# A change to a kernel

A Trainium2 kernel in Tile for eight cores. Each change is traced through the code before it is run; then its result is given, and at the end why.

## The inputs

From the reference program:

~~~python
kernel_name = 'mk_flamingo_gated_d2_seqx_r4_94df68'
~~~

The reference program's inputs, by name, type and shape, before any split over the cores:

~~~text
x: bfloat16 [8, 512, 256]
ctx_1024: bfloat16 [8, 512, 256]
g_xattn: bfloat16 [2]
g_ffn: bfloat16 [2]
L0_xattn_Wq: bfloat16 [256, 256]
L0_xattn_Wk: bfloat16 [256, 256]
L0_xattn_Wv: bfloat16 [256, 256]
L0_ffn_router_weight: bfloat16 [64, 256]
L0_ffn_expert_bias: bfloat16 [64]
L0_ffn_w1: bfloat16 [64, 256, 128]
L0_ffn_w2: bfloat16 [64, 128, 256]
L0_ffn_sw1: bfloat16 [512, 256]
L0_ffn_sw2: bfloat16 [256, 512]
L1_xattn_Wq: bfloat16 [256, 256]
L1_xattn_bq: bfloat16 [256]
L1_xattn_Wk: bfloat16 [256, 256]
L1_xattn_bk: bfloat16 [256]
L1_xattn_Wv: bfloat16 [256, 256]
L1_xattn_bv: bfloat16 [256]
L1_xattn_Wo: bfloat16 [256, 256]
L1_ffn_Wg: bfloat16 [8, 256]
L1_ffn_W1: bfloat16 [8, 704, 256]
L1_ffn_W2: bfloat16 [8, 256, 704]
L1_ffn_W3: bfloat16 [8, 704, 256]
~~~

## The kernel

This version passes the check below.

~~~python
from contextlib import ExitStack
import concourse.bass as bass
from concourse import mybir
F32 = mybir.dt.float32
BF = mybir.dt.bfloat16
HF = mybir.dt.float16
ALU = mybir.AluOpType
ACT = mybir.ActivationFunctionType
AX = mybir.AxisListType
GROUPS = [list(range(8))]
NT = 4
CAP = 96
def input_shard_spec():
    c8 = ("core_a", "core_b", "hbm")
    return {
        "x": (c8, None, None),
        "ctx_1024": (c8, None, None),
        "L1_ffn_W1": (c8, None, None),
        "L1_ffn_W2": (c8, None, None),
        "L1_ffn_W3": (c8, None, None),
    }
def kernel(tc, ins, outs):
    nc = tc.nc
    out = outs[0]
    ins = {k: v[:] for k, v in ins.items()}
    V, S, G, PE = nc.vector, nc.scalar, nc.gpsimd, nc.tensor
    pid = nc.vector.partition_id()
    with (
        tc.sbuf_pool(name="const", bufs=1) as cp,
        tc.sbuf_pool(name="work", bufs=2) as wp,
        tc.psum_pool(name="ps", bufs=2) as pp,
        tc.psum_pool(name="acc", bufs=4) as ap_,
        ExitStack() as late,
    ):
        def ps(shape=None, dt=F32):
            t = pp.tile([128, 2, 512], F32, name="ps", tag="ps")
            return t
        def acc():
            return ap_.tile([128, 512], F32, name="acc", tag="acc")
        def acc1():
            return ap_.tile([128, 1, 512], F32, name="acc", tag="acc")
        moe0 = ExitStack()
        mp = moe0.enter_context(tc.sbuf_pool(name="moe0", bufs=1, side="right"))
        pre = ExitStack()
        rp = pre.enter_context(tc.sbuf_pool(name="pre", bufs=1, side="right"))
        xb = cp.tile([128, NT, 256], BF, name="xb")
        nc.sync.dma_start(out=xb[:], in_=ins["x"][0].rearrange("(i p) d -> p i d", p=128))
        cb = cp.tile([128, NT, 256], BF, name="cb")
        nc.scalar.dma_start(out=cb[:], in_=ins["ctx_1024"][0].rearrange("(i p) d -> p i d", p=128))
        def load_k(name):
            t = cp.tile([128, 2, 256], BF, name=name)
            nc.sync.dma_start(out=t[:], in_=ins[name].rearrange("(p k) e -> p k e", k=2))
            return t
        def load_n(name, eng):
            t = cp.tile([128, 2, 256], BF, name=name)
            eng.dma_start(out=t[:], in_=ins[name].rearrange("(t p) e -> p t e", p=128))
            return t
        wk0 = load_k("L0_xattn_Wk")
        wq0 = load_k("L0_xattn_Wq")
        wv0 = load_k("L0_xattn_Wv")
        gx = cp.tile([128, 4], F32, name="gx")
        gb = cp.tile([128, 4], BF, name="gb")
        nc.scalar.dma_start(out=gb[:, 0:2], in_=ins["g_xattn"].unsqueeze(0).to_broadcast([128, 2]))
        nc.scalar.dma_start(out=gb[:, 2:4], in_=ins["g_ffn"].unsqueeze(0).to_broadcast([128, 2]))
        w1e = rp.tile([128, 6, 256], BF, name="w1e")
        w3e = rp.tile([128, 6, 256], BF, name="w3e")
        for t, nm in ((w1e, "L1_ffn_W1"), (w3e, "L1_ffn_W3")):
            nc.scalar.dma_start(out=t[:, 0:5, :], in_=ins[nm][0, 0:640, :].rearrange("(t p) d -> p t d", p=128))
            nc.scalar.dma_start(out=t[0:64, 5, :], in_=ins[nm][0, 640:704, :])
        w2e = rp.tile([128, 2, 704], BF, name="w2e")
        nc.scalar.dma_start(out=w2e[:], in_=ins["L1_ffn_W2"][0].rearrange("(t p) h -> p t h", p=128))
        rw = cp.tile([64, 256], BF, name="rw")
        nc.sync.dma_start(out=rw[:], in_=ins["L0_ffn_router_weight"])
        ebias = cp.tile([128, 64], BF, name="ebias")
        nc.sync.dma_start(out=ebias[:], in_=ins["L0_ffn_expert_bias"].unsqueeze(0).to_broadcast([128, 64]))
        sw1 = mp.tile([128, 4, 256], BF, name="sw1")
        nc.sync.dma_start(out=sw1[:], in_=ins["L0_ffn_sw1"].rearrange("(t p) d -> p t d", p=128))
        sw2 = mp.tile([128, 2, 512], BF, name="sw2")
        nc.sync.dma_start(out=sw2[:], in_=ins["L0_ffn_sw2"].rearrange("(t p) f -> p t f", p=128))
        wq1 = load_n("L1_xattn_Wq", nc.scalar)
        wk1 = load_n("L1_xattn_Wk", nc.scalar)
        wv1 = load_n("L1_xattn_Wv", nc.scalar)
        wo1 = load_n("L1_xattn_Wo", nc.scalar)
        wg1 = cp.tile([8, 256], BF, name="wg1")
        nc.scalar.dma_start(out=wg1[:], in_=ins["L1_ffn_Wg"])
        bqp = cp.tile([128, 4], BF, name="bqp")
        bkp = cp.tile([128, 4], BF, name="bkp")
        G.memset(bqp[:], 0.0)
        G.memset(bkp[:], 0.0)
        for j in range(4):
            G.memset(bkp[32 * j:32 * j + 1, :], 1.0)
        with nc.allow_non_contiguous_dma("small bias"):
            for j in range(4):
                for t, nm in ((bqp, "L1_xattn_bq"), (bkp, "L1_xattn_bk")):
                    nc.sync.dma_start(
                        out=t[32 * j + 1:32 * j + 17, :],
                        in_=ins[nm].rearrange("(t j m) -> j m t", j=4, m=16)[j],
                    )
        bvb = cp.tile([128, 256], BF, name="bvb")
        nc.sync.dma_start(out=bvb[:], in_=ins["L1_xattn_bv"].unsqueeze(0).to_broadcast([128, 256]))
        def load_chunk(c):
            s = slice(8 * c, 8 * c + 8)
            w1c = mp.tile([128, 8, 2, 128], BF, name="w1c", tag="w1c", bufs=4)
            w2c = mp.tile([128, 8, 256], BF, name="w2c", tag="w2c", bufs=4)
            nc.sync.dma_start(out=w1c[:], in_=ins["L0_ffn_w1"][s].rearrange("e (p k) f -> p e k f", k=2))
            nc.sync.dma_start(out=w2c[:], in_=ins["L0_ffn_w2"][s].rearrange("e f h -> f e h"))
            return w1c, w2c
        identf = cp.tile([128, 128], F32, name="identf")
        G.memset(identf[:], 1.0)
        G.affine_select(identf[:], identf[:], pattern=[[-1, 128]], compare_op=ALU.is_equal, fill=0.0, base=0, channel_multiplier=1)
        ident = cp.tile([128, 128], BF, name="ident")
        V.tensor_copy(ident[:], identf[:])
        identh = cp.tile([128, 128], HF, name="identh")
        V.tensor_copy(identh[:], identf[:])
        cmask = cp.tile([128, 128], F32, name="cmask")
        G.memset(cmask[:], 0.0)
        G.affine_select(cmask[:], cmask[:], pattern=[[-1, 128]], compare_op=ALU.is_ge, fill=-1e30, base=0, channel_multiplier=1)
        upper = cp.tile([128, 128], BF, name="upper")
        G.memset(upper[:], 1.0)
        G.affine_select(upper[:], upper[:], pattern=[[1, 128]], compare_op=ALU.is_gt, fill=0.0, base=0, channel_multiplier=-1)
        onesb = cp.tile([128, 128], BF, name="onesb")
        G.memset(onesb[:], 1.0)
        before = cp.tile([128, 8, 8], F32, name="before")
        G.memset(before[:], 1.0)
        G.affine_select(before[:], before[:], pattern=[[1, 8], [-1, 8]], compare_op=ALU.is_gt, fill=0.0, base=0, channel_multiplier=0)
        mhalf = cp.tile([128, NT], F32, name="mhalf")
        G.memset(mhalf[:], -0.5)
        S.activation(gx[:], gb[:], ACT.Tanh)
        def transpose_to(dst, src, m, k=128, dt=BF, eng=None):
            p = ps()
            if dt == BF:
                pv = p[:].bitcast(BF) if hasattr(p[:], "bitcast") else p[:]
                pv = pv.rearrange("p a b -> p (a b)")[0:m, 0:k]
                PE.transpose(pv, src, ident[0:k, 0:k])
            else:
                pv = p[:].rearrange("p a b -> p (a b)")[0:m, 0:k]
                PE.transpose(pv, src, identf[0:k, 0:k])
            (eng or V).tensor_copy(dst, pv) if eng is not S else S.copy(dst, pv)
        def ps_bf(p):
            return p[:].rearrange("p a b -> p (a b)").bitcast(BF)
        ctxT = cp.tile([128, 2, 512], BF, name="ctxT")
        for k in range(2):
            p = acc1()
            pv = ps_bf(p)
            for i in range(NT):
                PE.transpose(pv[:, i * 128:(i + 1) * 128], cb[:, i, k::2], ident[:])
            V.tensor_copy(ctxT[:, k, :], pv[:, 0:512])
        wpk = rp.tile([128, 4352], BF, name="wpk")
        G.memset(wpk[:, 2816 + 5 * 256:], 0.0)
        wall = cp.tile([128, 8, 4352], BF, name="wall")
        for m, src in enumerate((w1e, w3e)):
            for k in range(2):
                p = acc1()
                pv = ps_bf(p)
                for t in range(6):
                    r = 128 if t < 5 else 64
                    PE.transpose(pv[:, t * 128:t * 128 + r], src[0:r, t, k::2], ident[0:r, 0:r])
                S.copy(wpk[:, m * 1408 + k * 704:m * 1408 + (k + 1) * 704], pv[:, 0:704])
        for t in range(6):
            r = 128 if t < 5 else 64
            p = acc1()
            pv = ps_bf(p)
            for dt_ in range(2):
                PE.transpose(pv[0:r, dt_ * 128:(dt_ + 1) * 128], w2e[:, dt_, t * 128:t * 128 + r], ident[:])
            S.copy(wpk[0:r, 2816 + t * 256:2816 + (t + 1) * 256], pv[0:r, 0:256])
        with tc.collective(replica_groups=GROUPS, shared_outs=[wall[:]], sems=1, stream="w") as cc:
            inc = cc.remote_dma_broadcast_einops(wall[:], wpk[:], remote_sem=cc.sems[0], repeat="R p f -> S p R f")
            cc.wait_inc(cc.sems[0], inc, acquire=[wall[:]])
        xr = cp.tile([128, NT, 256], F32, name="xr")
        V.tensor_copy(xr[:], xb[:])
        def layernorm():
            xn = wp.tile([128, NT, 256], F32, name="xn", tag="xn", bufs=1)
            mv = wp.tile([128, NT, 2], F32, name="mv", tag="mv")
            rs = wp.tile([128, NT], F32, name="rs", tag="rs")
            st = wp.tile([128, NT, 6], F32, name="st", tag="st")
            for i in range(NT):
                V.bn_stats(st[:, i, :], xr[:, i, :])
                V.bn_aggr(mv[:, i, :], st[:, i, :])
            V.tensor_scalar(rs[:], mv[:, :, 1], 1e-5, None, op0=ALU.add)
            G.tensor_tensor(rs[:], rs[:], mhalf[:], op=ALU.pow)
            for i in range(NT):
                V.tensor_scalar(xn[:, i, :], xr[:, i, :], mv[:, i, 0:1], rs[:, i:i + 1], op0=ALU.subtract, op1=ALU.mult)
            return xn
        def ln_transposed(name, lo=False, pool=cp):
            xn = layernorm()
            hi = pool.tile([128, 2, 512], HF, name=name)
            low = pool.tile([128, 2, 512], HF, name=name + "l") if lo else None
            for k in range(2):
                p = acc1()
                pf = p[:, 0, :]
                for i in range(NT):
                    PE.transpose(pf[:, i * 128:(i + 1) * 128], xn[:, i, k::2], identf[:])
                S.copy(hi[:, k, :], pf)
                if lo:
                    V.tensor_tensor(low[:, k, :], pf, hi[:, k, :], op=ALU.subtract)
            return hi, low
        kT = rp.tile([128, 2, 512], HF, name="kT0")
        for e in range(2):
            p = acc1()
            for k in range(2):
                PE.matmul(p[:, 0, :], wk0[:, k, e * 128:(e + 1) * 128], ctxT[:, k, :], start=k == 0, stop=k == 1)
            S.copy(kT[:, e, :], p[:, 0, :])
        v0 = rp.tile([128, NT, 256], HF, name="v0")
        for i in range(NT):
            p = acc1()
            for k in range(2):
                PE.matmul(p[:, 0, 0:256], ctxT[:, k, i * 128:(i + 1) * 128], wv0[:, k, :], start=k == 0, stop=k == 1)
            V.tensor_copy(v0[:, i, :], p[:, 0, 0:256])
        xT, _ = ln_transposed("xT0")
        qT = rp.tile([128, 2, 512], HF, name="qT0")
        for e in range(2):
            p = acc1()
            for k in range(2):
                PE.matmul(p[:, 0, :], wq0[:, k, e * 128:(e + 1) * 128], xT[:, k, :], start=k == 0, stop=k == 1)
            S.copy(qT[:, e, :], p[:, 0, :])
        for i in range(NT):
            n = (i + 1) * 128
            p = ps()
            sc = p[:, 0, 0:n]
            for e in range(2):
                PE.matmul(sc, qT[:, e, i * 128:n], kT[:, e, 0:n], start=e == 0, stop=e == 1)
            V.tensor_tensor(p[:, 0, n - 128:n], p[:, 0, n - 128:n], cmask[:], op=ALU.add)
            nm = wp.tile([128, 1], F32, name="nm", tag="nm")
            V.reduce_max(nm[:], sc, axis=AX.X)
            V.tensor_scalar(nm[:], nm[:], -0.0625, None, op0=ALU.mult)
            pr = wp.tile([128, 512], HF, name="pr", tag="pr")
            rsum = wp.tile([128, 1], F32, name="rsum", tag="rsum")
            S.activation(pr[:, 0:n], sc, ACT.Exp, bias=nm[:], scale=0.0625, accum_out=rsum[:])
            pt = acc1()
            ptv = ps_bf(pt).bitcast(HF)
            for j in range(i + 1):
                PE.transpose(ptv[:, j * 128:(j + 1) * 128], pr[:, j * 128:(j + 1) * 128], identh[:])
            pT = wp.tile([128, 512], HF, name="pT", tag="pT")
            V.tensor_copy(pT[:, 0:n], ptv[:, 0:n])
            o = acc()
            for j in range(i + 1):
                PE.matmul(o[:, 0:256], pT[:, j * 128:(j + 1) * 128], v0[:, j, :], start=j == 0, stop=j == i)
            rg = wp.tile([128, 1], F32, name="rg", tag="rg")
            V.reciprocal(rg[:], rsum[:])
            V.tensor_tensor(rg[:], rg[:], gx[:, 0:1], op=ALU.mult)
            V.scalar_tensor_tensor(xr[:, i, :], o[:, 0:256], rg[:], xr[:, i, :], op0=ALU.mult, op1=ALU.add)
        pre.close()
        gp = moe0.enter_context(tc.sbuf_pool(name="gate", bufs=1, side="right", reuse_waits="tile"))
        def transposed_weight(name, src, pad_cols):
            n = 512 if pad_cols else 256
            t = cp.tile([128, 2, n], BF, name=name)
            if pad_cols:
                G.memset(t[:], 0.0)
            for k in range(2):
                p = acc1()
                pv = ps_bf(p)
                for r in range(2):
                    PE.transpose(pv[:, r * 128:(r + 1) * 128], src[:, r, k::2], ident[:])
                if pad_cols:
                    dst = t[:, k, :].rearrange("p (h m) -> p h m", m=32)[:, :, 1:17]
                    V.tensor_copy(dst, pv[:, 0:256].rearrange("p (h m) -> p h m", m=16))
                else:
                    V.tensor_copy(t[:, k, :], pv[:, 0:256])
            return t
        def small_T(name, src, n):
            t = cp.tile([128, 2, n], BF, name=name)
            p = acc1()
            pv = ps_bf(p)
            for k in range(2):
                PE.transpose(pv[:, k * n:(k + 1) * n], src[:, k::2], ident[0:n, 0:n])
            V.tensor_copy(t[:], pv[:, 0:2 * n].rearrange("p (k n) -> p k n", k=2))
            return t
        rwT = small_T("rwT", rw, 64)
        wgT = small_T("wgT", wg1, 8)
        sw1T = cp.tile([128, 2, 512], BF, name="sw1T")
        for k in range(2):
            p = acc1()
            pv = ps_bf(p)
            for t in range(4):
                PE.transpose(pv[:, t * 128:(t + 1) * 128], sw1[:, t, k::2], ident[:])
            V.tensor_copy(sw1T[:, k, :], pv[:, 0:512])
        sw2T = cp.tile([128, 4, 256], BF, name="sw2T")
        for f in range(4):
            p = acc1()
            pv = ps_bf(p)
            for r in range(2):
                PE.transpose(pv[:, r * 128:(r + 1) * 128], sw2[:, r, f * 128:(f + 1) * 128], ident[:])
            V.tensor_copy(sw2T[:, f, :], pv[:, 0:256])
        hT, hTl = ln_transposed("xT1", lo=True)
        cw = cp.tile([128, NT, 64], F32, name="cw")
        sel = cp.tile([128, NT, 64], BF, name="sel")
        for i in range(NT):
            p = acc1()
            lg = p[:, 0, 0:64]
            q = 0
            for a in (hT, hTl):
                for k in range(2):
                    PE.matmul(lg, a[:, k, i * 128:(i + 1) * 128], rwT[:, k, :], start=q == 0, stop=q == 3)
                    q += 1
            sg = wp.tile([128, 64], F32, name="sg", tag="sg")
            S.activation(sg[:], lg, ACT.Sigmoid)
            sb = wp.tile([128, 64], F32, name="sb", tag="sb")
            V.tensor_tensor(sb[:], sg[:], ebias[:], op=ALU.add)
            m8 = wp.tile([128, 8], F32, name="m8", tag="m8")
            V.max(m8[:], sb[:])
            V.tensor_scalar(sel[:, i, :], sb[:], m8[:, 5:6], None, op0=ALU.is_ge)
            tot = wp.tile([128, 1], F32, name="tot", tag="tot")
            V.scalar_tensor_tensor(cw[:, i, :], sb[:], m8[:, 5:6], sg[:], op0=ALU.is_ge, op1=ALU.mult, accum_out=tot[:])
            V.tensor_scalar(tot[:], tot[:], 1e-20, None, op0=ALU.add)
            V.reciprocal(tot[:], tot[:])
            V.tensor_scalar(cw[:, i, :], cw[:, i, :], tot[:], None, op0=ALU.mult)
        cnt = cp.tile([128, 64], F32, name="cnt")
        p = acc1()
        for i in range(NT):
            PE.matmul(p[:, 0, 0:64], onesb[:], sel[:, i, :], start=i == 0, stop=i == NT - 1)
        V.tensor_copy(cnt[:], p[:, 0, 0:64])
        cnts = mp.tile([128, 8, 64], F32, name="cnts")
        with tc.collective(replica_groups=GROUPS, shared_outs=[cnts[:]], sems=1, stream="c") as cc:
            inc = cc.remote_dma_broadcast_einops(cnts[:], cnt[:], remote_sem=cc.sems[0], repeat="R p f -> S p R f")
            cc.wait_inc(cc.sems[0], inc, acquire=[cnts[:]])
        wqT = transposed_weight("wqT", wq1, True)
        wkT = transposed_weight("wkT", wk1, True)
        wvT = transposed_weight("wvT", wv1, False)
        wop = cp.tile([128, 2, 16, 32], BF, name="wop")
        G.memset(wop[:], 0.0)
        V.tensor_copy(wop[:, :, :, 0:16], wo1[:].rearrange("p t (h m) -> p t h m", m=16))
        woT = cp.tile([128, 4, 256], BF, name="woT")
        for t in range(4):
            p = acc1()
            pv = ps_bf(p)
            for r in range(2):
                PE.transpose(pv[:, r * 128:(r + 1) * 128], wop[:, r, 4 * t:4 * t + 4, :].rearrange("p h m -> p (h m)"), ident[:])
            V.tensor_copy(woT[:, t, :], pv[:, 0:256])
        k1T = cp.tile([128, 4, 512], HF, name="k1T")
        for t in range(4):
            p = acc1()
            for k in range(2):
                PE.matmul(p[:, 0, :], wkT[:, k, t * 128:(t + 1) * 128], ctxT[:, k, :], start=k == 0, stop=k == 1)
            V.tensor_scalar(k1T[:, t, :], p[:, 0, :], bkp[:, t:t + 1], None, op0=ALU.add)
        va = cp.tile([128, NT, 16, 32], HF, name="va")
        G.memset(va[:], 0.0)
        for i in range(NT):
            p = acc1()
            for k in range(2):
                PE.matmul(p[:, 0, 0:256], ctxT[:, k, i * 128:(i + 1) * 128], wvT[:, k, :], start=k == 0, stop=k == 1)
            V.tensor_tensor(va[:, i, :, 0:16], p[:, 0, 0:256].rearrange("p (h m) -> p h m", m=16), bvb[:].rearrange("p (h m) -> p h m", m=16), op=ALU.add)
        bef = cp.tile([128, 8, 1], F32, name="bef")
        V.tensor_copy(bef[:], before[:, bass.ds(pid, 1), :].rearrange("p a r -> p r a"))
        prod = mp.tile([128, 8, 64], F32, name="prod")
        V.tensor_tensor(prod[:], cnts[:], bef[:].to_broadcast([128, 8, 64]), op=ALU.mult)
        room = cp.tile([128, 64], F32, name="room")
        V.tensor_reduce(room[:], prod[:].rearrange("p r e -> p e r"), axis=AX.X, op=ALU.add)
        V.tensor_scalar(room[:], room[:], -1.0, float(CAP), op0=ALU.mult, op1=ALU.add)
        cwT = cp.tile([64, 512], HF, name="cwT")
        pT_ = ps()
        for i in range(NT):
            p = acc1()
            for j in range(i + 1):
                PE.matmul(p[:, 0, 0:64], upper[:] if j == i else onesb[:], sel[:, j, :], start=j == 0, stop=j == i)
            ok = wp.tile([128, 64], F32, name="ok", tag="ok")
            V.tensor_tensor(ok[:], p[:, 0, 0:64], room[:], op=ALU.is_lt)
            V.tensor_tensor(cw[:, i, :], cw[:, i, :], ok[:], op=ALU.mult)
            PE.transpose(pT_[0:64, 0, i * 128:(i + 1) * 128], cw[:, i, :], identf[:])
        V.tensor_copy(cwT[:], pT_[0:64, 0, :])
        cwd = nc.dram_tensor("cwd", [64, 512], HF, kind="Internal")[:]
        nc.sync.dma_start(out=cwd[:, :], in_=cwT[:])
        accs = [acc() for _ in range(NT)]
        hs = mp.tile([128, 4, 512], HF, name="hs")
        for f2 in range(2):
            p = ps()
            for a in range(2):
                f = 2 * f2 + a
                for k in range(2):
                    PE.matmul(p[:, a, :], sw1T[:, k, f * 128:(f + 1) * 128], hT[:, k, :], start=k == 0, stop=k == 1)
            S.activation(hs[:, 2 * f2:2 * f2 + 2, :], p[:], ACT.Gelu_apprx_tanh)
        for i in range(NT):
            for f in range(4):
                PE.matmul(accs[i][:, 0:256], hs[:, f, i * 128:(i + 1) * 128], sw2T[:, f, :], start=f == 0, stop=False)
        for e2 in range(32):
            if e2 % 4 == 0:
                w1c, w2c = load_chunk(e2 // 4)
                gt = gp.tile([128, 8, 512], HF, name="gt", tag="gt", bufs=2)
                nc.sync.dma_start(out=gt[:], in_=cwd[8 * (e2 // 4):8 * (e2 // 4) + 8, :].unsqueeze(0).to_broadcast([128, 8, 512]))
            p = ps()
            for a in range(2):
                for k in range(2):
                    PE.matmul(p[:, a, :], w1c[:, 2 * (e2 % 4) + a, k, :], hT[:, k, :], start=k == 0, stop=k == 1)
            hm = wp.tile([128, 2, 512], HF, name="hm", tag="hm")
            S.activation(hm[:], p[:], ACT.Gelu_apprx_tanh)
            hg = wp.tile([128, 2, 512], HF, name="hg", tag="hg")
            V.tensor_tensor(hg[:], hm[:], gt[:, 2 * (e2 % 4):2 * (e2 % 4) + 2, :], op=ALU.mult)
            for a in range(2):
                for i in range(NT):
                    PE.matmul(accs[i][:, 0:256], hg[:, a, i * 128:(i + 1) * 128], w2c[:, 2 * (e2 % 4) + a, :], start=False, stop=e2 == 31 and a == 1)
        for i in range(NT):
            V.scalar_tensor_tensor(xr[:, i, :], accs[i][:, 0:256], gx[:, 2:3], xr[:, i, :], op0=ALU.mult, op1=ALU.add)
        moe0.close()
        lp = late.enter_context(tc.sbuf_pool(name="late", bufs=1, side="right", reuse_waits="tile"))
        aT, _ = ln_transposed("xT2", pool=lp)
        q1T = lp.tile([128, 4, 512], HF, name="q1T")
        for t in range(4):
            p = ps()
            for k in range(2):
                PE.matmul(p[:, 0, :], wqT[:, k, t * 128:(t + 1) * 128], aT[:, k, :], start=k == 0, stop=k == 1)
            V.tensor_scalar(q1T[:, t, :], p[:, 0, :], bqp[:, t:t + 1], 0.25, op0=ALU.add, op1=ALU.mult)
        oT = lp.tile([128, 4, 512], HF, name="oT")
        lim = lp.tile([128, 4, 2], F32, name="lim")
        def attention():
            def scores(t, kt, a):
                p = ps()
                for b in range(2):
                    j = 2 * a + b
                    PE.matmul(p[:, b, :], k1T[32 * j:32 * j + 32, t, kt * 128:(kt + 1) * 128], q1T[32 * j:32 * j + 32, t, :], start=True, stop=True, tile_position=(32 * j, 0))
                return p
            def weigh(O, L, t, kt, e):
                for j in range(4):
                    PE.matmul(O[32 * j:32 * j + 32, :], va[:, kt, 4 * t + j, :], e[:, j, :], start=kt == 0, stop=kt == NT - 1, tile_position=(0, 32 * j))
                for j in range(4):
                    PE.matmul(L[32 * j:32 * j + 32, :], onesb[:, 0:32], e[:, j, :], start=kt == 0, stop=kt == NT - 1, tile_position=(0, 32 * j))
                if kt == NT - 1:
                    V.tensor_reduce(lim[:, t, 0:1], L[:], axis=AX.X, op=ALU.min)
                    V.tensor_reduce(lim[:, t, 1:2], L[:], axis=AX.X, op=ALU.max)
                    rl = lp.tile([128, 512], F32, name="rl", tag="rl", bufs=2)
                    for hf in range(2):
                        cs = slice(256 * hf, 256 * hf + 256)
                        V.reciprocal(rl[:, cs], L[:, cs])
                        V.tensor_tensor(oT[:, t, cs], O[:, cs], rl[:, cs], op=ALU.mult)
            todo = []
            for t in range(4):
                O = acc()
                L = acc()
                for kt in range(NT):
                    e = lp.tile([128, 4, 512], BF, name="pe", tag="pe", bufs=3)
                    for a in range(2):
                        p = scores(t, kt, a)
                        S.activation(e[:, 2 * a:2 * a + 2, :], p[:], ACT.Exp)
                    todo.append((O, L, t, kt, e))
                    if len(todo) > 1:
                        weigh(*todo.pop(0))
            weigh(*todo.pop(0))
        attention()
        okv = lp.tile([128, 4, 2], F32, name="okv")
        V.tensor_scalar(okv[:, :, 0], lim[:, :, 0], 1e-25, None, op0=ALU.is_ge)
        V.tensor_scalar(okv[:, :, 1], lim[:, :, 1], 1e30, None, op0=ALU.is_le)
        oks = lp.tile([128, 1], F32, name="oks")
        V.tensor_reduce(oks[:], okv[:].rearrange("p a b -> p (a b)"), axis=AX.X, op=ALU.add)
        okb = lp.tile([128, 1], BF, name="okb")
        V.tensor_copy(okb[:], oks[:])
        p = acc1()
        PE.matmul(p[0:1, 0, 0:1], okb[:], onesb[:, 0:1], start=True, stop=True)
        oki = lp.tile([1, 1], mybir.dt.int32, name="oki")
        V.tensor_copy(oki[:], p[0:1, 0, 0:1])
        okr = nc.values_load(oki[0:1, 0:1], min_val=0, max_val=1024)
        with tc.If(okr < 1024):
            for t in range(4):
                for i in range(NT):
                    nmx = lp.tile([128, 4, 32], F32, name="nmx", tag="nmx", bufs=2)
                    V.memset(nmx[:], 0.0)
                    for a in range(2):
                        p = ps()
                        for b in range(2):
                            j = 2 * a + b
                            PE.matmul(p[:, b, :], q1T[32 * j:32 * j + 32, t, i * 128:(i + 1) * 128], k1T[32 * j:32 * j + 32, t, :], start=True, stop=True, tile_position=(32 * j, 0))
                        V.tensor_reduce(nmx[:, 2 * a:2 * a + 2, 0], p[:], axis=AX.X, op=ALU.max)
                    V.tensor_scalar(nmx[:, :, 0], nmx[:, :, 0], -1.0, None, op0=ALU.mult)
                    p = acc1()
                    PE.transpose(p[:, 0, 0:128], nmx[:].rearrange("p a b -> p (a b)"), identf[:])
                    V.tensor_tensor(q1T[:, t, i * 128:(i + 1) * 128], q1T[:, t, i * 128:(i + 1) * 128], p[:, 0, 0:128], op=ALU.add)
            attention()
        for i in range(NT):
            o = acc()
            for t in range(4):
                PE.matmul(o[:, 0:256], oT[:, t, i * 128:(i + 1) * 128], woT[:, t, :], start=t == 0, stop=t == 3)
            V.scalar_tensor_tensor(xr[:, i, :], o[:, 0:256], gx[:, 1:2], xr[:, i, :], op0=ALU.mult, op1=ALU.add)
        fT, fTl = ln_transposed("xT3", lo=True, pool=lp)
        cg = lp.tile([128, NT, 8], F32, name="cg")
        for i in range(NT):
            p = ps()
            lg = p[:, 0, 0:8]
            q = 0
            for a in (fT, fTl):
                for k in range(2):
                    PE.matmul(lg, a[:, k, i * 128:(i + 1) * 128], wgT[:, k, :], start=q == 0, stop=q == 3)
                    q += 1
            m8 = wp.tile([128, 8], F32, name="m8b", tag="m8")
            lgs = wp.tile([128, 8], F32, name="lgs", tag="lgs")
            V.tensor_copy(lgs[:], lg)
            V.max(m8[:], lgs[:])
            nm = wp.tile([128, 1], F32, name="nm1", tag="nm")
            V.tensor_scalar(nm[:], m8[:, 0:1], -1.0, None, op0=ALU.mult)
            sm = wp.tile([128, 1], F32, name="sm", tag="rsum")
            ex = wp.tile([128, 8], F32, name="ex", tag="ex")
            S.activation(ex[:], lgs[:], ACT.Exp, bias=nm[:], accum_out=sm[:])
            V.reciprocal(sm[:], sm[:])
            V.tensor_scalar(ex[:], ex[:], sm[:], None, op0=ALU.mult)
            tot = wp.tile([128, 1], F32, name="tot1", tag="tot")
            V.scalar_tensor_tensor(cg[:, i, :], lgs[:], m8[:, 1:2], ex[:], op0=ALU.is_ge, op1=ALU.mult, accum_out=tot[:])
            V.tensor_scalar(tot[:], tot[:], 1e-20, None, op0=ALU.add)
            V.reciprocal(tot[:], tot[:])
            V.tensor_tensor(tot[:], tot[:], gx[:, 3:4], op=ALU.mult)
            V.tensor_scalar(cg[:, i, :], cg[:, i, :], tot[:], None, op0=ALU.mult)
        for e in range(8):
            hgs = lp.tile([128, 6, 512], BF, name="hgs", tag="hgs", bufs=2)
            for t in range(6):
                r = 128 if t < 5 else 64
                p = ps()
                for m in range(2):
                    for k in range(2):
                        c0 = m * 1408 + k * 704 + t * 128
                        PE.matmul(p[0:r, m, :], wall[:, e, c0:c0 + r], fT[:, k, :], start=k == 0, stop=k == 1)
                s1 = lp.tile([128, 512], BF, name="s1", tag="s1", bufs=2)
                S.activation(s1[0:r, :], p[0:r, 0, :], ACT.Silu)
                V.tensor_tensor(hgs[0:r, t, :], s1[0:r, :], p[0:r, 1, :], op=ALU.mult)
            for i in range(NT):
                y = acc()
                for t in range(6):
                    r = 128 if t < 5 else 64
                    PE.matmul(y[:, 0:256], hgs[0:r, t, i * 128:(i + 1) * 128], wall[0:r, e, 2816 + t * 256:2816 + (t + 1) * 256], start=t == 0, stop=t == 5)
                V.scalar_tensor_tensor(xr[:, i, :], y[:, 0:256], cg[:, i, e:e + 1], xr[:, i, :], op0=ALU.mult, op1=ALU.add)
        xo = lp.tile([128, NT, 256], BF, name="xo")
        every = [lp.tile([128, 8, 256], BF, name=f"every{i}") for i in range(NT)]
        with tc.collective(replica_groups=GROUPS, shared_outs=[t[:] for t in every], sems=NT, stream="o") as cc:
            incs = []
            for i in range(NT):
                V.tensor_copy(xo[:, i, :], xr[:, i, :])
                incs.append(cc.remote_dma_broadcast_einops(every[i][:], xo[:, i, :], remote_sem=cc.sems[i], repeat="R p f -> S p R f"))
            for i in range(NT):
                cc.wait_inc(cc.sems[i], incs[i], acquire=[every[i][:]])
        for i in range(NT):
            (nc.sync if i % 2 else nc.scalar).dma_start(out=out[:, i * 128:(i + 1) * 128, :].rearrange("r p d -> p r d"), in_=every[i][:])
~~~

## The check

Each version is built for the chip and then run in the instruction-level simulator with its race detector on. The run must end, and the outputs must be finite and agree with the reference within bounds. A version can fail by a data race, a semaphore race, a deadlock, NaN or inf, wrong values, a read of memory that it has not written, or a refusal by the build. The simulator fills memory that was never written with NaN and refuses most reads of bytes that still belong to an earlier tile. Tile gives a tile its slot at its first write; tiles of one tag take their slots in the order in which the code first writes them, while other ready work may be reordered; a deadlock over slots is found when the kernel is built.

## Change 1, to the kernel above

~~~diff
--- before.py
+++ after.py
@@ -1,12 +1,14 @@
 from contextlib import ExitStack
 import concourse.bass as bass
-from concourse import mybir
+from concourse import dve_ops, mybir
 F32 = mybir.dt.float32
 BF = mybir.dt.bfloat16
 HF = mybir.dt.float16
 ALU = mybir.AluOpType
 ACT = mybir.ActivationFunctionType
 AX = mybir.AxisListType
+I32 = mybir.dt.int32
+ET = mybir.EngineType
 GROUPS = [list(range(8))]
 NT = 4
 CAP = 96
@@ -123,6 +125,8 @@
         before = cp.tile([128, 8, 8], F32, name="before")
         G.memset(before[:], 1.0)
         G.affine_select(before[:], before[:], pattern=[[1, 8], [-1, 8]], compare_op=ALU.is_gt, fill=0.0, base=0, channel_multiplier=0)
+        low3 = cp.tile([128, NT, 8], I32, name="low3")
+        G.iota(low3[:], pattern=[[0, NT], [-1, 8]], base=7, channel_multiplier=0)
         mhalf = cp.tile([128, NT], F32, name="mhalf")
         G.memset(mhalf[:], -0.5)
         S.activation(gx[:], gb[:], ACT.Tanh)
@@ -157,12 +161,12 @@
                     PE.transpose(pv[:, t * 128:t * 128 + r], src[0:r, t, k::2], ident[0:r, 0:r])
                 S.copy(wpk[:, m * 1408 + k * 704:m * 1408 + (k + 1) * 704], pv[:, 0:704])
         for t in range(6):
-            r = 128 if t < 5 else 64
+            h0, r0 = (t * 128, 0) if t < 5 else (576, 64)
             p = acc1()
             pv = ps_bf(p)
             for dt_ in range(2):
-                PE.transpose(pv[0:r, dt_ * 128:(dt_ + 1) * 128], w2e[:, dt_, t * 128:t * 128 + r], ident[:])
-            S.copy(wpk[0:r, 2816 + t * 256:2816 + (t + 1) * 256], pv[0:r, 0:256])
+                PE.transpose(pv[:, dt_ * 128:(dt_ + 1) * 128], w2e[:, dt_, h0:h0 + 128], ident[:])
+            S.copy(wpk[r0:, 2816 + t * 256:2816 + (t + 1) * 256], pv[r0:, 0:256])
         with tc.collective(replica_groups=GROUPS, shared_outs=[wall[:]], sems=1, stream="w") as cc:
             inc = cc.remote_dma_broadcast_einops(wall[:], wpk[:], remote_sem=cc.sems[0], repeat="R p f -> S p R f")
             cc.wait_inc(cc.sems[0], inc, acquire=[wall[:]])
@@ -181,8 +185,10 @@
             for i in range(NT):
                 V.tensor_scalar(xn[:, i, :], xr[:, i, :], mv[:, i, 0:1], rs[:, i:i + 1], op0=ALU.subtract, op1=ALU.mult)
             return xn
-        def ln_transposed(name, lo=False, pool=cp):
+        def ln_transposed(name, lo=False, pool=cp, rows=None):
             xn = layernorm()
+            if rows is not None:
+                S.copy(rows[:], xn[:])
             hi = pool.tile([128, 2, 512], HF, name=name)
             low = pool.tile([128, 2, 512], HF, name=name + "l") if lo else None
             for k in range(2):
@@ -390,7 +396,8 @@
         for i in range(NT):
             V.scalar_tensor_tensor(xr[:, i, :], accs[i][:, 0:256], gx[:, 2:3], xr[:, i, :], op0=ALU.mult, op1=ALU.add)
         moe0.close()
-        lp = late.enter_context(tc.sbuf_pool(name="late", bufs=1, side="right", reuse_waits="tile"))
+        attn = ExitStack()
+        lp = attn.enter_context(tc.sbuf_pool(name="attn", bufs=1, side="right", reuse_waits="tile"))
         aT, _ = ln_transposed("xT2", pool=lp)
         q1T = lp.tile([128, 4, 512], HF, name="q1T")
         for t in range(4):
@@ -467,59 +474,165 @@
             for t in range(4):
                 PE.matmul(o[:, 0:256], oT[:, t, i * 128:(i + 1) * 128], woT[:, t, :], start=t == 0, stop=t == 3)
             V.scalar_tensor_tensor(xr[:, i, :], o[:, 0:256], gx[:, 1:2], xr[:, i, :], op0=ALU.mult, op1=ALU.add)
-        fT, fTl = ln_transposed("xT3", lo=True, pool=lp)
-        cg = lp.tile([128, NT, 8], F32, name="cg")
-        for i in range(NT):
-            p = ps()
-            lg = p[:, 0, 0:8]
+        attn.close()
+        lp = late.enter_context(tc.sbuf_pool(name="late", bufs=1, side="right", reuse_waits="tile"))
+        slot_id = lp.tile([128, 1024], HF, name="slot_id")
+        G.iota(slot_id[:], pattern=[[1, 1024]], base=0, channel_multiplier=0, allow_small_or_imprecise_dtypes=True)
+        xgT = lp.tile([128, 2, 1536], BF, name="xgT")
+        G.memset(xgT[:, :, 1024:], 0.0)
+        yT = lp.tile([128, 2, 1536], BF, name="yT")
+        xn3 = lp.tile([128, NT, 256], HF, name="xn3")
+        fT, fTl = ln_transposed("xT3", lo=True, pool=lp, rows=xn3)
+        lgs = lp.tile([128, NT, 8], F32, name="lgs")
+        p = acc1()
+        for i in range(NT):
             q = 0
             for a in (fT, fTl):
                 for k in range(2):
-                    PE.matmul(lg, a[:, k, i * 128:(i + 1) * 128], wgT[:, k, :], start=q == 0, stop=q == 3)
+                    PE.matmul(p[:, 0, 8 * i:8 * i + 8], a[:, k, i * 128:(i + 1) * 128], wgT[:, k, :], start=q == 0, stop=q == 3)
                     q += 1
-            m8 = wp.tile([128, 8], F32, name="m8b", tag="m8")
-            lgs = wp.tile([128, 8], F32, name="lgs", tag="lgs")
-            V.tensor_copy(lgs[:], lg)
-            V.max(m8[:], lgs[:])
-            nm = wp.tile([128, 1], F32, name="nm1", tag="nm")
-            V.tensor_scalar(nm[:], m8[:, 0:1], -1.0, None, op0=ALU.mult)
-            sm = wp.tile([128, 1], F32, name="sm", tag="rsum")
-            ex = wp.tile([128, 8], F32, name="ex", tag="ex")
-            S.activation(ex[:], lgs[:], ACT.Exp, bias=nm[:], accum_out=sm[:])
-            V.reciprocal(sm[:], sm[:])
-            V.tensor_scalar(ex[:], ex[:], sm[:], None, op0=ALU.mult)
-            tot = wp.tile([128, 1], F32, name="tot1", tag="tot")
-            V.scalar_tensor_tensor(cg[:, i, :], lgs[:], m8[:, 1:2], ex[:], op0=ALU.is_ge, op1=ALU.mult, accum_out=tot[:])
-            V.tensor_scalar(tot[:], tot[:], 1e-20, None, op0=ALU.add)
-            V.reciprocal(tot[:], tot[:])
-            V.tensor_tensor(tot[:], tot[:], gx[:, 3:4], op=ALU.mult)
-            V.tensor_scalar(cg[:, i, :], cg[:, i, :], tot[:], None, op0=ALU.mult)
+        V.tensor_copy(lgs[:], p[:, 0, 0:32].rearrange("p (i e) -> p i e", e=8))
+        key = lp.tile([128, NT, 8], I32, name="key")
+        V.tensor_scalar(key[:], lgs[:].bitcast(I32), -8, None, op0=ALU.bitwise_and)
+        V.tensor_tensor(key[:], key[:], low3[:], op=ALU.bitwise_or)
+        keyf = key[:].bitcast(F32)
+        top = lp.tile([128, NT, 8], F32, name="top")
+        for i in range(NT):
+            V.max(top[:, i, :], keyf[:, i, :])
+        sel1 = lp.tile([128, NT, 8], F32, name="sel1")
+        V.tensor_tensor(sel1[:], keyf, top[:, :, 1:2].to_broadcast([128, NT, 8]), op=ALU.is_ge)
+        selb = lp.tile([128, 2, NT, 8], BF, name="selb")
+        V.tensor_copy(selb[:, 0], sel1[:])
+        pre1 = lp.tile([128, NT, 8], F32, name="pre1")
+        V.memset(pre1[:], 0.0)
+        for e in range(1, 8):
+            V.tensor_tensor(pre1[:, :, e:e + 1], pre1[:, :, e - 1:e], sel1[:, :, e - 1:e], op=ALU.add)
+        V.tensor_copy(selb[:, 1], pre1[:])
+        pc = acc1()
+        for g in range(2):
+            for i in range(NT):
+                PE.matmul(pc[:, 0, 8 * g:8 * g + 8], onesb[:], selb[:, g, i, :], start=i == 0, stop=i == NT - 1)
+        cnti = lp.tile([128, 16], I32, name="cnti")
+        V.tensor_scalar(cnti[:, 0:8], pc[:, 0, 0:8], 1.0, None, op0=ALU.max)
+        V.tensor_copy(cnti[:, 8:16], pc[:, 0, 8:16])
+        pl = acc1()
+        for i in range(NT):
+            o = pl[:, 0, 8 * i:8 * i + 8]
+            for j in range(NT):
+                PE.matmul(o, onesb[:], selb[:, 1, j, :], start=j == 0, stop=False)
+            for j in range(i + 1):
+                PE.matmul(o, upper[:] if j == i else onesb[:], selb[:, 0, j, :], start=False, stop=j == i)
+        place = lp.tile([128, NT, 8], F32, name="place")
+        V.scalar_tensor_tensor(place[:], pl[:, 0, 0:32].rearrange("p (i e) -> p i e", e=8), 1.0, sel1[:], op0=ALU.add, op1=ALU.mult)
+        sa = lp.tile([128, NT], F32, name="sa")
+        sb_ = lp.tile([128, NT], F32, name="sb_")
+        V.tensor_reduce(sa[:], place[:], axis=AX.X, op=ALU.max)
+        V.tensor_reduce(sb_[:], place[:], axis=AX.X, op=ALU.add)
+        isa_ = lp.tile([128, NT, 8], F32, name="isa")
+        V.tensor_tensor(isa_[:], place[:], sa[:].unsqueeze(2).to_broadcast([128, NT, 8]), op=ALU.is_equal)
+        V.tensor_tensor(sb_[:], sb_[:], sa[:], op=ALU.subtract)
+        V.tensor_scalar(sb_[:], sb_[:], -1.0, None, op0=ALU.add)
+        V.tensor_scalar(sa[:], sa[:], -1.0, None, op0=ALU.add)
+        ex = lp.tile([128, NT, 8], F32, name="ex")
+        big = lp.tile([128, NT], F32, name="big")
+        V.tensor_reduce(big[:], lgs[:], axis=AX.X, op=ALU.max)
+        V.tensor_tensor(ex[:], lgs[:], big[:].unsqueeze(2).to_broadcast([128, NT, 8]), op=ALU.subtract)
+        S.activation(ex[:], ex[:], ACT.Exp)
+        sm = lp.tile([128, NT], F32, name="sm")
+        V.tensor_reduce(sm[:], ex[:], axis=AX.X, op=ALU.add)
+        V.reciprocal(sm[:], sm[:])
+        V.tensor_tensor(ex[:], ex[:], sm[:].unsqueeze(2).to_broadcast([128, NT, 8]), op=ALU.mult)
+        V.tensor_tensor(ex[:], ex[:], sel1[:], op=ALU.mult)
+        tot = lp.tile([128, NT], F32, name="tot1")
+        V.tensor_reduce(tot[:], ex[:], axis=AX.X, op=ALU.add)
+        V.tensor_tensor(isa_[:], isa_[:], ex[:], op=ALU.mult)
+        wa = lp.tile([128, NT], F32, name="wa")
+        wb = lp.tile([128, NT], F32, name="wb")
+        V.tensor_reduce(wa[:], isa_[:], axis=AX.X, op=ALU.add)
+        V.tensor_tensor(wb[:], tot[:], wa[:], op=ALU.subtract)
+        V.tensor_scalar(tot[:], tot[:], 1e-20, None, op0=ALU.add)
+        V.reciprocal(tot[:], tot[:])
+        V.tensor_scalar(tot[:], tot[:], gx[:, 3:4], None, op0=ALU.mult)
+        V.tensor_tensor(wa[:], wa[:], tot[:], op=ALU.mult)
+        V.tensor_tensor(wb[:], wb[:], tot[:], op=ALU.mult)
+        ohw = lp.tile([128, NT, 1024], HF, name="ohw")
+        oh = lp.tile([128, NT, 1024], HF, name="oh")
+        for i in range(NT):
+            ob = lp.tile([128, 1024], HF, name="ob", tag="ob", bufs=1)
+            V.tensor_scalar(ohw[:, i, :], slot_id[:], sa[:, i:i + 1], wa[:, i:i + 1], op0=ALU.is_equal, op1=ALU.mult)
+            V.tensor_scalar(ob[:], slot_id[:], sb_[:, i:i + 1], wb[:, i:i + 1], op0=ALU.is_equal, op1=ALU.mult)
+            V.tensor_tensor(ohw[:, i, :], ohw[:, i, :], ob[:], op=ALU.add)
+            V.tensor_scalar(oh[:, i, :], ohw[:, i, :], 0.0, None, op0=ALU.not_equal)
+        for h in range(2):
+            p = ps()
+            for k in range(2):
+                for i in range(NT):
+                    PE.matmul(p[:, k, :], xn3[:, i, k::2], oh[:, i, h * 512:(h + 1) * 512], start=i == 0, stop=i == NT - 1)
+            S.copy(xgT[:, :, h * 512:(h + 1) * 512], p[:])
+        back = lp.tile([128, 8, 512], HF, name="back")
+        for s_ in range(8):
+            p = acc1()
+            pv = ps_bf(p).bitcast(HF)
+            for i in range(NT):
+                PE.transpose(pv[:, i * 128:(i + 1) * 128], ohw[:, i, s_ * 128:(s_ + 1) * 128], identh[:])
+            V.tensor_copy(back[:, s_, :], pv[:, 0:512])
+        def reg(col, engines, hi):
+            return nc.values_load(
+                cnti[0:1, col:col + 1], engines=engines, min_val=0, max_val=hi,
+                skip_runtime_bounds_check_because="counts of 512 tokens, two experts each",
+            )
+        hgs_ = [lp.tile([128, 6, 512], BF, name=f"hgs{b}") for b in range(2)]
+        s1_ = [lp.tile([128, 512], BF, name=f"s1{b}") for b in range(2)]
+        xe_ = [lp.tile([128, 2, 512], BF, name=f"xe{b}") for b in range(2)]
         for e in range(8):
-            hgs = lp.tile([128, 6, 512], BF, name="hgs", tag="hgs", bufs=2)
+            n = reg(e, [ET.PE, ET.Activation, ET.DVE], 512)
+            off = reg(8 + e, [ET.DVE], 1024)
+            rp, ra, rv = (g.shape_register(e % 2) for g in (PE, S, V))
+            for g, x in ((PE, rp), (S, ra), (V, rv)):
+                g.move_shape([x], [[(1, n)]])
+            xe = xe_[e % 2]
+            V.tensor_copy(xe[:], xgT[:, :, bass.ds(off, 512)])
+            hgs = hgs_[e % 2]
             for t in range(6):
-                r = 128 if t < 5 else 64
+                h0 = t * 128 if t < 5 else 576
                 p = ps()
                 for m in range(2):
                     for k in range(2):
-                        c0 = m * 1408 + k * 704 + t * 128
-                        PE.matmul(p[0:r, m, :], wall[:, e, c0:c0 + r], fT[:, k, :], start=k == 0, stop=k == 1)
-                s1 = lp.tile([128, 512], BF, name="s1", tag="s1", bufs=2)
-                S.activation(s1[0:r, :], p[0:r, 0, :], ACT.Silu)
-                V.tensor_tensor(hgs[0:r, t, :], s1[0:r, :], p[0:r, 1, :], op=ALU.mult)
-            for i in range(NT):
+                        c0 = m * 1408 + k * 704 + h0
+                        PE.matmul(p[:, m, :].shape_from_register(rp), wall[:, e, c0:c0 + 128], xe[:, k, :].shape_from_register(rp), start=k == 0, stop=k == 1)
+                s1 = s1_[t % 2]
+                S.activation(s1[:, :].shape_from_register(ra), p[:, 0, :].shape_from_register(ra), ACT.Silu)
+                V.custom_op(
+                    dve_ops.TENSOR_MUL_SAT, out=hgs[:, t, :].shape_from_register(rv), in0=s1[:, :].shape_from_register(rv),
+                    in1=p[:, 1, :].shape_from_register(rv), s0=3.3e38, s1=-3.3e38,
+                )
+            for d in range(2):
                 y = acc()
                 for t in range(6):
-                    r = 128 if t < 5 else 64
-                    PE.matmul(y[:, 0:256], hgs[0:r, t, i * 128:(i + 1) * 128], wall[0:r, e, 2816 + t * 256:2816 + (t + 1) * 256], start=t == 0, stop=t == 5)
-                V.scalar_tensor_tensor(xr[:, i, :], y[:, 0:256], cg[:, i, e:e + 1], xr[:, i, :], op0=ALU.mult, op1=ALU.add)
+                    c0 = 2816 + t * 256 + d * 128
+                    PE.matmul(y[:].shape_from_register(rp), wall[:, e, c0:c0 + 128], hgs[:, t, :].shape_from_register(rp), start=t == 0, stop=t == 5)
+                V.tensor_copy(yT[:, d, bass.ds(off, 512)], y[:])
+        accs1 = [acc() for _ in range(NT)]
+        for s_ in range(8):
+            p = ps()
+            pv = ps_bf(p)
+            for d in range(2):
+                PE.transpose(pv[:, d * 128:(d + 1) * 128], yT[:, d, s_ * 128:(s_ + 1) * 128], ident[:])
+            yr = lp.tile([128, 256], BF, name="yr", tag="yr", bufs=4)
+            if s_ % 2:
+                S.copy(yr[:], pv[:, 0:256])
+            else:
+                V.tensor_copy(yr[:], pv[:, 0:256])
+            for i in range(NT):
+                PE.matmul(accs1[i][:, 0:256], back[:, s_, i * 128:(i + 1) * 128], yr[:], start=s_ == 0, stop=s_ == 7)
         xo = lp.tile([128, NT, 256], BF, name="xo")
-        every = [lp.tile([128, 8, 256], BF, name=f"every{i}") for i in range(NT)]
-        with tc.collective(replica_groups=GROUPS, shared_outs=[t[:] for t in every], sems=NT, stream="o") as cc:
+        every = [wall[:, :, i * 256:(i + 1) * 256] for i in range(NT)]
+        with tc.collective(replica_groups=GROUPS, shared_outs=every, sems=NT, stream="o") as cc:
             incs = []
             for i in range(NT):
-                V.tensor_copy(xo[:, i, :], xr[:, i, :])
-                incs.append(cc.remote_dma_broadcast_einops(every[i][:], xo[:, i, :], remote_sem=cc.sems[i], repeat="R p f -> S p R f"))
-            for i in range(NT):
-                cc.wait_inc(cc.sems[i], incs[i], acquire=[every[i][:]])
-        for i in range(NT):
-            (nc.sync if i % 2 else nc.scalar).dma_start(out=out[:, i * 128:(i + 1) * 128, :].rearrange("r p d -> p r d"), in_=every[i][:])
+                V.tensor_tensor(xo[:, i, :], accs1[i][:, 0:256], xr[:, i, :], op=ALU.add)
+                incs.append(cc.remote_dma_broadcast_einops(every[i], xo[:, i, :], remote_sem=cc.sems[i], repeat="R p f -> S p R f"))
+            for i in range(NT):
+                cc.wait_inc(cc.sems[i], incs[i], acquire=[every[i]])
+        for i in range(NT):
+            (nc.sync if i % 2 else nc.scalar).dma_start(out=out[:, i * 128:(i + 1) * 128, :].rearrange("r p d -> p r d"), in_=every[i])
~~~

### Trace

1. Hunks in order.
 - Imports: `dve_ops`, `I32`, `ET`.
 - `low3`: new int32 const tile, [128, 4, 8].
 - W2 packing: the last hidden tile becomes rows 576..703, with `r0 = 64`.
 - `ln_transposed`: gains `rows`.
 - Pools: `late` splits into `attn` (closed early) and a new `late`.
 - Gate: per-token code becomes batched keys, counts, places and weights.
 - Dispatch: one-hots `ohw`/`oh`, gathered `xgT`, combine matrix `back`.
 - Expert loop: runs on register counts `n` and offsets `off`, through `hgs_`, `s1_`, `xe_`, `yT`.
 - Combine: `accs1`.
 - Output exchange: lands in slices of `wall` instead of `every` tiles.

2. W2 tail. For t=5, `h0, r0 = 576, 64`; the transpose fills 128 partitions with hidden 576..703, and `S.copy(wpk[r0:, ...], pv[r0:, 0:256])` keeps 640..703 on partitions 64..127. Is the lower half written? `G.memset(wpk[:, 2816 + 5 * 256:], 0.0)` covers columns 4096..4351 on all partitions. In the expert loop `h0 = 576` reads W1/W3 columns up to 576+128 = 704, inside each 704 block. Rows 576..639 are computed twice, but the second copy meets zero weights. The hidden sum is right.

3. Space. With 32-byte rounding, const totals 122,336 bytes: `wall` 69,632, and 52,704 for the rest including `low3` at 128. Work totals 18,560: `xn` 4096, `hm`+`hg` 8192, `pr`+`pT` 4096, the rest 2176. The new late pool holds:
 - `slot_id` 2048, `xgT` 6144, `yT` 6144, `xn3` 2048
 - `xT3` pair 4096, small gate tiles 1440
 - `ohw` 8192, `oh` 8192, `ob` 2048, `back` 8192
 - `hgs_` 12,288, `s1_` 2048, `xe_` 4096, `yr` 2048, `xo` 2048

 That is 71,072. The sum is 211,968 against 208 KiB = 212,992, the usable figure that the Trainium skill's SBUF page gives approximately. It fits by under 1024 bytes. `attn.close()` precedes the new pool, so the two are not added. Reusing `wall` for the output saves 16 KiB and makes this fit.

4. Gate keys. `bitwise_and` with -8 clears three mantissa bits, and `low3` = 7-e is ORed in, so the keys of a token differ. `V.max` gives descending values and `top[:, :, 1:2]` is the second, so exactly two experts pass `is_ge`. Three lost bits of an fp32 logit change only near ties. A bitwise op on int32 is raw in the Trainium skill's DVE scalar-operand page.

5. Counts and offsets. `pre1[e]` adds `sel1` for e' < e and reaches at most 2, exact in bf16. `pc` columns 0:8 are counts and 8:16 offsets. Does the second group's start destroy the first? The PSUM page says start clears bits and not data, and group 0 has finished all four matmuls. It does not. The same holds for the sequential groups in `p` and `pl`. Offsets for expert 7 are at most 1024.

6. Places. `pl` is the expert's offset plus the number of earlier tokens that chose it. With `+1` times `sel1`, `sa` is the larger and `sb_` the sum minus it; both then lose 1. All 1024 slots are used once, since 512 tokens pick two each. `slot_id` in fp16 is exact to 2048. `isa_` picks the weight of the larger place, and `wb` is the remainder. Should a weight round to zero in fp16, `oh` drops that column and its contribution is zero anyway.

7. Gather. `xn3[:, i, k::2]` against `oh` gives feature 2p+k by slot in `p[:, k, :]`; k selects a separate bank. W1/W3 were transposed with `k::2`, so the layouts agree. `xgT` columns 0..1023 come from two halves, and 1024..1535 from the memset.

8. Expert trips. Expert 0: `off`=0; `xe` takes 512 columns and `n` is the count, at least 1. Expert 7: `off`+512 ≤ 1536. Matmul, Silu and multiply all use shape `n`, so `hgs`, `s1` and `p` are read only where this trip wrote them. A zero count gives one column, overwritten by the next expert at the same offset, or lying at 1024 for the last. The fixed pairs `hgs_`, `xe_` and `s1_` alternate and Tile orders their reuse. `TENSOR_MUL_SAT` has its definition left out; its inputs are one SBUF and one PSUM operand, within the one-PSUM-input rule.

9. Full read of `y`. The matmuls write `y[:].shape_from_register(rp)`, n columns, while `V.tensor_copy(yT[:, d, bass.ds(off, 512)], y[:])` reads all 512. Are columns n..511 a refused read? Their content is older data: the `acc` banks had full 512-column fp32 writes in attention or `ln_transposed`, so they are not never-written NaN. The `back` transposes leave fp16 pairs, whose high half cannot have an fp32 all-ones exponent without being an fp16 NaN. The leftover is finite.
 Does it reach the result? Expert e's tail starts at off+n, exactly the next expert's offset. The same engine writes there next, and after expert 7 the tail starts at 1024, while the combine reads only 0..1023. Values are unharmed. Whether the check counts ownership by the declared 512-column tile or by the run-time columns is not printed. This stays the open risk.

10. Combine. `yT` transposes to slot rows by 256 features in natural order, matching W2's `dt_` blocks. `back[:, s_, tokens]` is slot by token with weights, gate included. Four `accs1` tiles fill the four acc slots and the loop asks for no other acc tile; `ps` and `yr` rotate independently. No slot cycle.

11. Output into `wall`. Could a peer write `wall` while experts still read columns 0..1023? `shared_outs=every` names those slices, so the collective's ready signal depends on local readers as it did for the reused `every` slots. `acquire=[every[i]]` precedes each output DMA. The four slices are disjoint and each has its own semaphore.

12. Weighing. Routing, layouts, space and the exchange all close. The riskiest new access is the 512-column read of `y` after an n-column write. The next expert's write to `yT` at off+n closes its value; its ownership is not settled by the printed code. The forecast is a pass, with a refused stale read as the chief alternative.

Verdict before the run: it passes the check (chance of passing: 60 in 100).

### Result

The version read memory that it had not written, or went out of bounds.

~~~text
concourse.bass_interp.WorkerFailure: Worker process crashed during simulation: 1 (exit code 1), 2 (exit code 1), 3 (exit code 1), 4 (exit code 1), 5 (exit code 1), 6 (exit code 1), 7 (exit code 1), 8 (exit code 1)
Worker 1 raised RuntimeError: Attempt to read data for psum tensor acc_2609 (id: 271) accessed memory that's potentially conflicting with
- acc_2332 (line 43, id: 251)
- acc_2519 (line 43, id: 261)
~~~

## Trying a fix

Step 9's open risk is the fault: `acc_2609` is most likely a `y` read across 512 columns after n-column matmuls. Line 43 is `acc1()`'s return, so `acc_2332` and `acc_2519` are earlier `acc1` tiles owning the tail. Each `y` must own all its bytes before that copy.

~~~diff
--- before.py
+++ after.py
@@ -609,4 +609,5 @@
             for d in range(2):
                 y = acc()
+                V.memset(y[:], 0.0)
                 for t in range(6):
                     c0 = 2816 + t * 256 + d * 128
~~~

The memset writes all 512 fp32 columns of every `y`, so the copy reads n fresh sums and a zero tail. The first matmul's start overwrites its columns, and Tile orders memset, matmuls and copy. No SBUF, bank or slot is added, and the later expert still overwrites the tail in `yT`. The risks are faults not yet reached: the write to `yT` at a register offset, and the exchange into slices of `wall`. Chance of passing: 77 in 100.

The patched version passed the check.

The run confirms that with `V.memset(y[:], 0.0)` no read is refused; the patched version was not run on a chip. The patch cures the fault that the check reports: the full copy now reads n sums and zeros. By the code it changes no value that the combine reads. It keeps the whole change but adds 16 memsets of 512 columns, on which the first matmuls wait. By the code, a copy that reads only n columns would need no memset.

## Why change 1 failed

The rule that decides is the check's own: it refuses most reads of bytes that still belong to an earlier tile, this copy's among them, and taking a slot does not hand over bytes that the new tile never writes. Before the change the matmuls wrote `y[:, 0:256]` and the consumer read the same columns. By the code only the checker objects: the leftover is finite and the combine never reads it (not run on a chip).

The trace in hindsight. Step 9 found the exact lines but left them open: "Whether the check counts ownership by the declared 512-column tile or by the run-time columns is not printed." The check as printed settles enough, since it names bytes and not tiles. Step 9 itself listed the older writers, then let harmless values stand in for permission to read, and step 12 forecast a pass on it. Rotating the four slots from `ln_transposed` to the first `y` would have shown both earlier owners: a 512-column fp32 tile, and over its first 256 columns a `back` transpose of 512 fp16.

Step 9's "exactly the next expert's offset" fails for an expert with a count of zero: there n is 1 and the next expert's offset is off itself. Values stay right, as step 8 argues, because each expert writes from its own offset on. Step 3's sums recount correctly.

To carry over. When a change gives a producer a run-time shape, compare every consumer's columns with that count; most reads past the columns that the tile itself has written are refused by this check where those bytes still belong to an earlier tile, even when they never reach the result.
